# A change to a kernel

A Trainium2 kernel in raw Bass. Each change is traced through the code before it is run; then its result is given, and at the end why.

## The inputs

From the reference program:

~~~python
kernel_name = 'mk_adj_preln_d2_adj_r2_7ee320'
~~~

The reference program's inputs, by name, type and shape:

~~~text
x: float32 [8192, 128]
adj: float32 [8192, 8192]
L0_gnn_W: float32 [128, 128]
L0_gnn_b: float32 [128]
L1_gnn_gcn_w: float32 [128, 128]
L1_gnn_gcn_b: float32 [128]
L1_gnn_ln_g: float32 [128]
L1_gnn_ln_b: float32 [128]
L1_gnn_w_in: float32 [128, 512]
L1_gnn_conv_w: float32 [256, 4]
L1_gnn_conv_b: float32 [256]
L1_gnn_w_xp: float32 [256, 40]
L1_gnn_w_dt: float32 [8, 256]
L1_gnn_b_dt: float32 [256]
L1_gnn_A_log: float32 [256, 16]
L1_gnn_D_skip: float32 [256]
L1_gnn_w_out: float32 [256, 128]
~~~

## The kernel

This version passes the check below. Parts that the changes do not touch are left out, as marked.

~~~python
from contextlib import ExitStack
import concourse.bass as bass
from concourse import mybir
P = 128
N = 8192
F = 128
DI = 256
DS = 16
RANK = 8
HALVES = DI // P
STRIP = 1024
NS = N // STRIP
TPS = STRIP // P
BJ = 256
JT = BJ // P
NB = N // BJ
BPS = STRIP // BJ
# ... lines 18 to 23 stand in the diff
ARENA = 25 * STRIP + T + 8
CPS = STRIP // T
CT = T // P
NBC = 2 * DS
RANKS = NBC
LOW = 2 * NBC
KP = LOW + NBC
KD = KP + RANK
CONV = 4
LN_EPS = 1e-5
DEG_EPS = 1e-9
HSB = 10
# ... lines 36 to 46 stand in the diff
SPARED = 3
F32 = mybir.dt.float32
# ... lines 49 to 55 left out
def chunk_at(g, stage):
    k, n = divmod(g - stage, DS)
    return k if n == 0 and 0 <= k < NCH else None
def build(nc, adj, x, w0t, b0, gcn_w, gcn_b, ln_g, ln_b, w_in, conv_rows, conv_b, w_x, w_dt, b_dt, a_log, d_skip,
# ... lines 60 to 70 left out
    loads += [("C", k, p) for k in (0, 1) for p in pairs_of[k]]
    loads += [("C", k, p) for k in (2, 3) for p in pairs_of[k][BPS // 2:]]
    loads += [("C", k, p) for k in range(4, NCH) for p in pairs_of[k]]
# ... lines 74 to 80 stand in the diff
        slot_of.append(slot)
    adds_at, blocks_at = {}, {}
# ... lines 83 to 91 left out
    adds_per_strip = NB - 1
# ... lines 93 to 95 left out
    for q, (phase, i, _) in enumerate(loads):
# ... lines 97 to 102 left out
    FIRST_SLOT, LAST_SLOT = GCN, DS * (NCH - 1) + STORE + 1
    slots = list(range(FIRST_SLOT - 1, LAST_SLOT))
    products = {g: [] for g in slots}
    units = {k: [(k, p, j) for p in pairs_of[k] for j in range(PJ)] for k in range(NCH)}
    ahead = BPS // 2 * PJ
# ... lines 108 to 127 stand in the diff
    for g in range(FIRST_SLOT, LAST_SLOT):
        for stage, kinds in ((GCN, ["gcn"]), (OUT, ["out"]), (TRANSPOSE, ["tr"]), (XZ, ["xz0"]), (XZ + 1, ["xz1"]),
                             (XZ + 2, ["xz2"]), (XZ + 3, ["xz3"]), (DBC, ["dbc"]), (DT, ["dt0"]),
# ... lines 131 to 134 left out
    misc_at = {key: m for m, key in enumerate(misc)}
    with ExitStack() as ctx:
        def sb(name, shape, dt=F32):
            return ctx.enter_context(nc.sbuf_tensor(name, shape, dt))
        def sem(name):
            return ctx.enter_context(nc.semaphore(name))
        ring = sb("ring", [P, RING, BLOCK])
# ... lines 142 to 147 left out
        adj_parts = nc.alloc_sbuf_tensor_at("adj_parts", [P, 2, 2, STRIP], F32R, offset=arena_offset + 4 * N)
# ... lines 149 to 151 left out
        def work(cols):
            top[0] += cols
            assert top[0] <= ARENA
            return arena[:, top[0] - cols:top[0]]
# ... lines 156 to 158 left out
        rowacc = [work(BLOCK) for _ in range(2)]
        top[0] = after_xs
        s0 = work(STRIP)
# ... lines 162 to 167 stand in the diff
            for d in dims:
                size *= d
            v = work(size)
# ... lines 171 to 173 left out
        s1 = [work2(T) for _ in range(S1B)]
        gbuf = work2(CT, F)
# ... lines 176 to 179 left out
        bcv = work2(T)
# ... lines 181 to 188 left out
        yg = work2(HALVES, T)
        x1t = work2(CT, F)
        parts = [sb(f"parts{i}", [KD, T], F32R) for i in range(2)]
        ident = sb("ident", [P, P])
        pick = sb("pick", [KP, NBC], F32R)
        ones = sb("ones", [P, 1])
# ... lines 195 to 197 left out
        gb_sb = sb("gb_sb", [P, F])
# ... lines 199 to 201 left out
        cols_sb = sb("cols_sb", [P, 3, HALVES])
# ... lines 203 to 209 left out
        stats = sb("stats", [P, TPS, 6])
        mv = sb("mv", [P, TPS, 2])
        base = sb("base", [P, TPS])
        minus_half = sb("minus_half", [P, TPS])
        rstd = sb("rstd", [P, TPS])
        nmr = sb("nmr", [P, TPS])
        ps = ctx.enter_context(nc.psum_tensor("ps", [P, 8, MM], F32))
        acc0 = [ps[:, 0:2, :], ps[:, 2:4, :]]
        ps_deg = ps[:, 4, 0:TPS]
# ... lines 219 to 221 left out
        y_ps = ps[:, 0:2, :]
        misc_ps = ps[:, 7, :]
# ... lines 224 to 230 stand in the diff
        consts_done = sem("consts_done")
        wdt_low = sem("wdt_low")
        wdt_placed = sem("wdt_placed")
        wdt_ready = sem("wdt_ready")
# ... lines 235 to 240 stand in the diff
        base_ready = sem("base_ready")
        pow_done = sem("pow_done")
        norm_ready = sem("norm_ready")
        normed = sem("normed")
        h0_ready = sem("h0_ready")
        part_ready = sem("part_ready")
        layer0_sum = sem("layer0_sum")
# ... lines 248 to 250 left out
        x1_out = [sem(f"x1_out{i}") for i in range(2)]
        l1_staged = sem("l1_staged")
        l1_out = sem("l1_out")
        l1_back = [sem(f"l1_back{i}") for i in range(S1B)]
# ... lines 255 to 260 left out
        pieces_done = sem("pieces_done")
        s1_ready = sem("s1_ready")
# ... lines 263 to 274 stand in the diff
        c_out = sem("c_out")
        c_in = [sem(f"c_in{i}") for i in range(CSB)]
# ... lines 277 to 284 left out
        nsum_done = sem("nsum_done")
        y_free = sem("y_free")
        yg_ready = sem("yg_ready")
        x1t_in = sem("x1t_in")
        out_done = sem("out_done")
        NORM_C = 2 * NS
# ... lines 291 to 293 left out
        def rows(v, n):
            return v.rearrange("p (t f) -> p t f", t=n)
        def halves(v):
# ... lines 297 to 302 stand in the diff
            eng.wait_ge(misc_free, misc_at[kind, k] + 1)
        QUADS = DS // 4
        QUAD_CHUNKS = NCH - SPARED
        def sums(k, n):
            if k < QUAD_CHUNKS:
                return QUADS * k + n // 4 + 1
            return QUADS * QUAD_CHUNKS + DS // 2 * (k - QUAD_CHUNKS) + n // 2 + 1
# ... lines 310 to 321 left out
        def _(sp):
            def load(q):
                _, i, s = loads[q]
                old = last_in_slot[q]
                if old is not None:
                    if old in adds_at:
                        sp.wait_ge(adds_done, adds_at[old])
                    if old in blocks_at:
                        sp.wait_ge(blocks_done, blocks_at[old])
                    if old in pieces_at:
                        sp.wait_ge(lo_ready, pieces_at[old])
                    sp.wait_ge(ring_in[slot_of[q]], 16 * (turn_of[q] - 1))
# ... lines 334 to 343 stand in the diff
                for b in range(BPS):
                    if i:
                        sp.wait_ge(adds_done, adds_per_strip * i)
                        sp.wait_ge(diag_done, i)
                        sp.wait_ge(diag_in[b], 16 * i)
                    sp.dma_start(diag[:, b, :], adj[BPS * i + b, i]).then_inc(diag_in[b], 16)
# ... lines 350 to 352 left out
            q = first_c
            for g in slots:
# ... lines 355 to 360 stand in the diff
                        sp.wait_ge(c_in[pair % CSB], 16 * (pair // CSB))
                    sp.dma_start(csb[pair % CSB], c_dram[k:k + 1, n * T:(n + 2) * T].rearrange("a (n t) -> a n t", n=2)
                                 .to_broadcast([P, 2, T])).then_inc(c_in[pair % CSB], 16)
# ... lines 364 to 368 left out
        def _(pool):
            nc.gpsimd.memset(wdt_sb[:, :], 0.0).then_inc(cleared, 1)
            nc.gpsimd.memset(wx_sb[:, :, RANKS:LOW], 0.0).then_inc(cleared, 1)
# ... lines 372 to 391 stand in the diff
                        pool.wait_ge(dbu_done, DS * (k - 1))
                    pool.wait_ge(dt_ready, k + 1)
                    pool.wait_ge(u_ready, k + 1)
# ... lines 395 to 401 stand in the diff
                    buf = hs[g % HSB]
                    pool.wait_ge(state_saved, g + 1)
                    pool.wait_ge(c_in[g // 2 % CSB], 16 * (g // (2 * CSB) + 1))
                    c_row = csb[g // 2 % CSB][:, g % 2:g % 2 + 1, :].to_broadcast([P, HALVES, T])
                    nc.gpsimd.tensor_tensor(buf, buf, c_row, ALU.mult).then_inc(mult_done, 1)
                    k, n = divmod(g, DS)
                    if k < QUAD_CHUNKS and n % 4 == 2 and n >= 6:
# ... lines 409 to 411 left out
                        nc.gpsimd.tensor_tensor(first, first, second, ALU.add).then_inc(quad_done, 1)
# ... lines 413 to 425 left out
        def _(dve):
            steps = [0]
            def step(ins):
                steps[0] += 1
                ins.then_inc(dve_step, 1)
                dve.wait_ge(dve_step, steps[0])
            powers = [0]
            def tile_stats(tiles, first=0):
                for t, v in enumerate(tiles, first):
                    ins = nc.vector.bn_stats(stats[:, t, :], v)
                return ins
# ... lines 437 to 451 stand in the diff
                for r, c in ((0, 0), (RANKS, 0), (LOW, LOW)):
                    nc.vector.tensor_copy(pick[r:r + NBC, :], ident[r:r + NBC, c:c + NBC])
                ranks = slice(RANKS, RANKS + RANK)
                step(nc.vector.tensor_copy(wdt_parts[ranks, :], wdt_sb[ranks, :]))
                nc.vector.tensor_tensor(l1_stage[ranks, 0:DI], wdt_sb[ranks, :], wdt_parts[ranks, :].bitcast(F32),
                                        ALU.subtract).then_inc(wdt_low, 1)
# ... lines 458 to 467 left out
            def scale_h0(i):
                dve.wait_ge(pow_done, powers[0])
                deg = dcol[:, i * TPS:(i + 1) * TPS]
                nc.vector.tensor_copy(deg, rstd[:, :]).then_inc(norm_ready, 1)
                dve.wait_ge(norm_ready, powers[0])
                hv = rows(h0[:, i * STRIP:(i + 1) * STRIP], TPS)
                nc.vector.tensor_tensor(hv, hv, deg.unsqueeze(2).to_broadcast([P, TPS, F]),
                                        ALU.mult).then_inc(h0_ready, 1)
            total_adds = 0
            for i in range(NS):
                order = [("ring", load_at["A", i, s]) for s in pass_a_order(i)] + [("diag", b) for b in range(BPS)]
                def arrived(where):
# ... lines 480 to 486 stand in the diff
                    dve.wait_ge(fold_done, i - 1)
                acc = rowacc[i % 2]
                first, second = arrived(order[0]), arrived(order[1])
                total_adds += 1
                nc.vector.tensor_tensor(acc, first, second, ALU.add).then_inc(adds_done, 1)
                for n, where in enumerate(order[2:]):
# ... lines 493 to 496 left out
                    if n == 4:
                        if i == 1:
                            constants()
                        if i == 2:
                            dve.wait_ge(wdt_placed, 16)
                            nc.vector.tensor_copy(wdt_parts[:, :], wdt_sb[0:KD, :]).then_inc(wdt_ready, 1)
                        dve.wait_ge(xs_in[i % 2], 16 * (i // 2 + 1))
# ... lines 504 to 515 stand in the diff
                buf, blk = r % 2, r // JT
                if a == 0:
                    s = loads[q][2]
                    dve.wait_ge(h_hi_ready, 2 * (blk + 1))
                    for layer, h in enumerate((h0, h1)):
                        nc.vector.tensor_tensor(h_parts[:, blk % 2, layer, 1, :],
                                                h[:, JT * s * F:JT * (s + 1) * F],
# ... lines 523 to 529 stand in the diff
                if stage == 0 and n:
                    dve.wait_ge(layer0_sum, n)
# ... lines 532 to 544 left out
                if stage == 3:
                    dve.wait_ge(xs_in[n % 2], 16 * (NS // 2 + n // 2 + 1))
                    if n >= 2:
                        dve.wait_ge(x1_out[n % 2], 16 * (n // 2))
                    if n:
                        dve.wait_ge(normed, NS + n)
# ... lines 551 to 553 left out
                tiles = [tile_of(x1[n % 2], t) for t in range(TPS)]
                if stage == 4:
# ... lines 556 to 564 stand in the diff
                strip_pieces = [(load_at["B", i, s], a) for s in reversed(range(BPS * (i + 1), NB)) for a in range(JT)]
                for m, (q, a) in enumerate(strip_pieces):
                    if r >= 2:
                        dve.wait_ge(pieces_done, r - 1)
# ... lines 569 to 575 stand in the diff
                    if handover[k] != g:
# ... lines 577 to 584 stand in the diff
                        nc.vector.tensor_copy(s1[k % S1B], sums_in).then_inc(s1_ready, 1)
                if 0 <= g < NCH * DS:
                    k, n = divmod(g, DS)
# ... lines 588 to 590 left out
                    if g:
                        dve.wait_ge(scan_done, 2 * g - 1)
# ... lines 593 to 598 stand in the diff
                    if g >= HSB:
                        k_old, n_old = divmod(g - HSB, DS)
                        if k_old < QUAD_CHUNKS and n_old % 4:
                            dve.wait_ge(quad_done, (g - HSB) // 4 + 1)
                        else:
                            dve.wait_ge(nsum_done, sums(k_old, n_old))
                    dve.wait_ge(dbu_done, g + 1)
# ... lines 606 to 653 stand in the diff
                        last = nc.tensor.matmul(acc[:, c, :], tile_of(h, JT * s + a),
                                                blk[:, (c * JT + a) * MM:(c * JT + a + 1) * MM],
                                                start=start and a == 0, stop=stop and a == JT - 1)
                return last
            pe.wait_ge(consts_done, 3)
            def diagonal(i):
                pe.wait_ge(h0_ready, i + 1)
                for b in range(BPS):
                    pe.wait_ge(diag_in[b], 16 * (i + 1))
# ... lines 663 to 676 stand in the diff
                if i >= 2:
                    pe.wait_ge(part_ready, i - 1)
# ... lines 679 to 726 left out
            for n, i in enumerate(reversed(range(NS - 2)), 1):
# ... lines 728 to 730 left out
                for m, (s, a) in enumerate(strip_pieces):
                    start, stop = m == 0, m == len(strip_pieces) - 1
                    pe.wait_ge(hi_ready, r + 1)
                    pe.wait_ge(h_lo_ready, 2 * (r // JT + 1))
                    last = split_product(acc0[i % 2], r, a, 0, start, stop)
                    if stop:
                        last.then_inc(layer0_sum, 1)
                    if start:
                        pe.wait_ge(l1_staged, n)
# ... lines 740 to 742 left out
                        through_w(n, i + 1)
            through_w(NS - 1, 0)
# ... lines 745 to 751 stand in the diff
                            pe.wait_ge(normed, NORM_C - k // 2)
                        else:
                            pe.wait_ge(s1_ready, k - 1)
                    last = nc.tensor.matmul(acc_c[k % 2] if k >= 2 else y_ps[:, k, :], tile_of(h1, PJ * p + j),
                                            blk[:, j * T:(j + 1) * T],
                                            start=first and j == 0, stop=last_p and j == PJ - 1)
                    if j == PJ - 1:
                        last.then_inc(blocks_done, 1)
            def use_misc(key):
                if misc_at[key]:
                    pe.wait_ge(misc_free, misc_at[key])
                return misc_ps
            c_products(products[FIRST_SLOT - 1])
# ... lines 765 to 771 stand in the diff
                    nc.tensor.matmul(b_ps[(g + 1) % 2], pick[:, nn:nn + 1].to_broadcast([KP, P]), pv[0:KP, :],
                                     start=True, stop=True).then_inc(b_ready, 1)
                for n in range(QUADS):
                    k = chunk_at(g, 4 * n + QSUM[n])
# ... lines 776 to 782 stand in the diff
                        last.then_inc(nsum_done, 1)
                G, odd = divmod(g - NSUM, 2)
                if not odd and QUAD_CHUNKS * DS // 2 <= G < NCH * DS // 2:
# ... lines 786 to 792 stand in the diff
                                                    start=pair == 0 and j == 0,
                                                    stop=pair == DS // 2 - 1 and j == 1)
                    last.then_inc(nsum_done, 1)
                k = chunk_at(g, GCN)
                if k is not None:
                    pe.wait_ge(s1_ready, k + 1)
                    m_ps = use_misc(("gcn", k))
                    for t in range(CT):
                        last = nc.tensor.matmul(m_ps[:, t * F:(t + 1) * F], s1[k % S1B][:, t * P:(t + 1) * P],
                                                gw_sb[:, :], start=True, stop=True)
                    last.then_inc(misc_full, 1)
                k = chunk_at(g, OUT)
                if k is not None:
                    pe.wait_ge(yg_ready, k + 1)
                    m_ps = use_misc(("out", k))
                    for t in range(CT):
                        for h in range(HALVES):
                            last = nc.tensor.matmul(m_ps[:, t * F:(t + 1) * F], yg[:, h, t * P:(t + 1) * P],
# ... lines 811 to 819 left out
                for c in range(2 * HALVES):
                    k = chunk_at(g, XZ + c)
                    if k is not None:
                        evacuated(pe, "tr", k)
                        m_ps = use_misc((f"xz{c}", k))
                        if c < HALVES:
                            pe.wait_ge(halo_done, k + 1)
                            pe.wait_ge(w_conv_ready, 1)
                            for tap in range(CONV):
                                last = nc.tensor.matmul(m_ps, w_conv[:, tap, c * P:(c + 1) * P],
                                                        h_t[:, 1 + tap:1 + tap + T],
                                                        start=tap == 0, stop=tap == CONV - 1)
                        else:
                            last = nc.tensor.matmul(m_ps, w_in_sb[:, c * P:(c + 1) * P], h_t[:, CONV:CONV + T],
                                                    start=True, stop=True)
                        last.then_inc(misc_full, 1)
                k = chunk_at(g, DBC)
                if k is not None:
                    pe.wait_ge(u_ready, k + 1)
                    m_ps = use_misc(("dbc", k))
                    for h in range(HALVES):
                        last = nc.tensor.matmul(m_ps[0:KD, :], wx_sb[:, h, :], u[k % 2][:, h, :],
                                                start=h == 0, stop=h == HALVES - 1)
                    last.then_inc(misc_full, 1)
                for h in range(HALVES):
# ... lines 845 to 851 stand in the diff
                c_products(products[g])
        @block.scalar
        def _(act):
# ... lines 855 to 861 left out
            def normalise(src, dst, n, func):
                for t in range(n):
                    last = nc.scalar.activation(dst[t], src[t], func, bias=nmr[:, t:t + 1], scale=rstd[:, t:t + 1])
                last.then_inc(normed, 1)
# ... lines 866 to 896 left out
            def high_part(r, q, a):
                buf, blk = r % 2, r // JT
                if r >= 2:
                    act.wait_ge(pieces_done, r - 1)
                if a == 0:
                    s = loads[q][2]
                    for layer, h in enumerate((h0, h1)):
                        if layer:
                            act.wait_ge(normed, NS + NS - s // BPS)
# ... lines 906 to 912 stand in the diff
                act.wait_ge(norm_ready, 2 * NS + n + 1)
# ... lines 914 to 917 left out
                act.dma_start(x1_dram[:, i * STRIP:(i + 1) * STRIP], x1[n % 2]).then_inc(x1_out[n % 2], 16)
# ... lines 919 to 926 left out
            def move_layer1(n, i):
# ... lines 928 to 936 left out
                act.dma_start(upper1_dram[:, i * STRIP:(i + 1) * STRIP], l1_stage).then_inc(l1_out, 16)
            layer1_input(0)
            r = 0
            for n, i in enumerate(reversed(range(NS - 2)), 1):
                strip_pieces = [(load_at["B", i, s], a) for s in reversed(range(BPS * (i + 1), NB)) for a in range(JT)]
                for m, (q, a) in enumerate(strip_pieces):
# ... lines 943 to 946 left out
                    if m == 7:
# ... lines 948 to 956 stand in the diff
                act.wait_ge(misc_full, misc_at[key] + 1)
                src = misc_of(*key)[0:dst.shape[0], :]
                nc.scalar.activation(dst, src, ACT.Identity if more else ACT.Copy, **more)\
                    .then_inc(misc_free, 1)
            for g in range(FIRST_SLOT, LAST_SLOT):
# ... lines 962 to 966 left out
                if 0 <= g + 2 < NCH * DS:
# ... lines 968 to 970 left out
                    for h in range(HALVES):
# ... lines 972 to 979 stand in the diff
                k = chunk_at(g, LOAD_X1)
                if k is not None:
                    act.wait_ge(out_done, 16 * k)
                    act.dma_start(x1t, rows(x1_dram[:, k * T:(k + 1) * T], CT)).then_inc(x1t_in, 16)
                k = chunk_at(g, BIAS)
# ... lines 985 to 995 stand in the diff
                        evacuated(act, "tr", k - 1)
                        nc.scalar.activation(h_t[:, 1:CONV], h_t[:, T + 1:T + CONV], ACT.Copy).then_inc(halo_done, 1)
# ... lines 998 to 1013 left out
                if k is not None:
                    evacuated(act, "xz1", k)
                    nc.scalar.activation(u[k % 2], cv, ACT.Silu).then_inc(u_ready, 1)
                    evacuated(act, "xz3", k)
# ... lines 1018 to 1029 stand in the diff
                    k = chunk_at(g, DT + h)
                    if k is not None:
                        if k >= 2 and h == 0:
                            act.wait_ge(w_ready, k - 1)
                        evacuate((f"dt{h}", k), dt[k % 2][:, h, :], bias=cols_sb[:, 1, h:h + 1], scale=1.0)
                k = chunk_at(g, SOFTPLUS)
# ... lines 1036 to 1041 stand in the diff
                    act.dma_start(rows(out[:, k * T:(k + 1) * T], CT), x1t).then_inc(out_done, 16)
            act.wait_ge(out_done, 16 * NCH)
# ... lines 1044 to 1083 left out
~~~

## The check

Each version is built for the chip and then run in the instruction-level simulator with its race detector on. The run must end, and the outputs must be finite and agree with the reference within bounds. A version can fail by a data race, a semaphore race, a deadlock, NaN or inf, wrong values, a read of memory that it has not written, or a refusal by the build. The simulator fills memory that was never written with NaN and refuses most reads of bytes that still belong to an earlier tile.

## Change 1, to the kernel above

~~~diff
--- before.py
+++ after.py
@@ -18,6 +18,7 @@
 BLOCK = JT * STRIP
 MM = 512
 RING = 7
+RING_A = RING + 1
 RING_C = 5
 T = 512
 NCH = N // T
@@ -36,11 +37,11 @@
 AHEAD = 12
 KEPT = 1
 DEGREE = 1
-GCN, BIAS, STATS, POWER, NORMALISE = -24, -23, -21, -21, -19
-TRANSPOSE, XZ, SILU, DBC, SPLIT = -13, -12, -7, -6, -5
-DT, SOFTPLUS, WEIGHTED_U = -4, -3, -2
+GCN, BIAS, STATS, AGGREGATE, NORMALISE = -25, -24, -23, -19, -18
+TRANSPOSE, XZ, SILU, DBC, SPLIT = -14, -13, -8, -7, -6
+DT, SOFTPLUS, WEIGHTED_U = -5, -4, -3
 QSUM, NSUM = (9, 9, 9, 7), 6
-LOAD_X1, SKIP, GATE, OUT, RESIDUAL, STORE = 22, 20, 21, 30, 31, 32
+LOAD_X1, SKIP, GATE, OUT, RESIDUAL, STORE = 22, 20, 22, 30, 31, 32
 PJ = 2 * JT
 S1B = 3
 CSB = 3
@@ -74,7 +75,7 @@
     load_at = {key: q for q, key in enumerate(loads)}
     slot_of, turn_of, last_in_slot = [], [], []
     for phase, _, _ in loads:
-        slot = (slot_of[-1] + 1) % (RING_C if phase == "C" else RING) if slot_of else 0
+        slot = (slot_of[-1] + 1) % {"A": RING_A, "B": RING, "C": RING_C}[phase] if slot_of else 0
         earlier = [q for q, other in enumerate(slot_of) if other == slot]
         last_in_slot.append(earlier[-1] if earlier else None)
         turn_of.append(len(earlier) + 1)
@@ -108,20 +109,20 @@
     products[FIRST_SLOT - 1] = units[2][:ahead] + units[3][:ahead] + units[0]
     rest = units[1] + units[2][ahead:] + units[3][ahead:] + [unit for k in range(4, NCH) for unit in units[k]]
     handover = {0: FIRST_SLOT}
-    end = DS * (NCH - 1) + GCN
+    end = DS * (NCH - 1) + GCN - 1
     n, due = 0, 0.0
     for g in range(FIRST_SLOT, end):
-        due += 1 if g < DT else (len(rest) - n - due) / (end - g)
+        due += (len(rest) - n - due) / (end - g) if g > DBC else n < len(units[1])
         while due >= 1 - 1e-6 and n < len(rest):
             k, p, j = rest[n]
             last = (p, j) == (pairs_of[k][-1], PJ - 1)
-            if k > 3 and g < handover.get(k - 2, end) or last and g + 1 < DS * (k - S1B) + GCN + 3:
+            if k > 3 and g < handover.get(k - 2, end) or last and g + 2 < DS * (k - S1B) + GCN + 6:
                 break
             products[g].append(rest[n])
             n, due = n + 1, due - 1
             if last:
-                handover[k] = g + 1
-                assert g + 1 <= DS * k + GCN
+                handover[k] = g + 2
+                assert g + 2 <= DS * k + GCN
     assert n == len(rest)
     block_end = {load_at["C", k, p]: g for g in slots for k, p, _ in products[g]}
     misc = []
@@ -162,6 +163,7 @@
         pre = work(STRIP)
         x1 = [work(STRIP) for _ in range(2)]
         l1_stage = work(STRIP)
+        eighth = work(BLOCK)
         top[0] = 0
         def work2(*dims):
             size = 1
@@ -224,7 +226,7 @@
         b_ps = [ps[:, 6, :], ps[:, 4, :]]
         dbu_ps = [ps[:, 5:7, :], ps[:, 5:3:-1, :]]
         weights_in = sem("weights_in")
-        ring_in = [sem(f"ring_in{i}") for i in range(RING)]
+        ring_in = [sem(f"ring_in{i}") for i in range(RING_A)]
         diag_in = [sem(f"diag_in{i}") for i in range(BPS)]
         xs_in = [sem(f"xs_in{i}") for i in range(2)]
         cleared = sem("cleared")
@@ -235,6 +237,7 @@
         a_done = sem("a_done")
         dve_step = sem("dve_step")
         adds_done = sem("adds_done")
+        rows_summed = sem("rows_summed")
         blocks_done = sem("blocks_done")
         diag_done = sem("diag_done")
         fold_done = sem("fold_done")
@@ -263,12 +266,13 @@
         misc_full = sem("misc_full")
         misc_free = sem("misc_free")
         relu_done = sem("relu_done")
+        stats_done = sem("stats_done")
         halo_done = sem("halo_done")
         w_conv_ready = sem("w_conv_ready")
         u_ready = sem("u_ready")
         sz_ready = sem("sz_ready")
         bc_high = sem("bc_high")
-        parts_ready = sem("parts_ready")
+        c_copied = sem("c_copied")
         dt_ready = sem("dt_ready")
         w_ready = sem("w_ready")
         b_ready = sem("b_ready")
@@ -297,6 +301,8 @@
             return v.rearrange("p (h c) -> p h c", c=MM)
         def piece_of(blk, a):
             return blk.rearrange("p (c a m) -> p a c m", c=CPS, a=JT)[:, a]
+        def slot_block(slot):
+            return ring[:, slot, :] if slot < RING else eighth
         def misc_of(kind, k):
             return misc_ps
         def evacuated(eng, kind, k):
@@ -334,10 +340,10 @@
                 if loads[q][0] == "C":
                     strip, c = divmod(i, CPS)
                     rows_in = adj[2 * s:2 * s + 2, strip, :, c * JT * T:(c + 1) * JT * T]
-                    sp.dma_start(ring[:, slot_of[q], :].rearrange("p (s a) -> p s a", s=2),
+                    sp.dma_start(slot_block(slot_of[q]).rearrange("p (s a) -> p s a", s=2),
                                  rows_in.rearrange("s p a -> p s a")).then_inc(ring_in[slot_of[q]], 16)
                 else:
-                    sp.dma_start(ring[:, slot_of[q], :], adj[s, i]).then_inc(ring_in[slot_of[q]], 16)
+                    sp.dma_start(slot_block(slot_of[q]), adj[s, i]).then_inc(ring_in[slot_of[q]], 16)
             for i in range(NS):
                 for s in pass_a_order(i):
                     load(load_at["A", i, s])
@@ -355,6 +361,8 @@
                 pair = (g + 4) // 2
                 if g % 2 == 0 and 0 <= pair < NCH * DS // 2:
                     k, n = divmod(2 * pair, DS)
+                    if pair == 0:
+                        sp.wait_ge(s1_ready, 2)
                     sp.wait_ge(c_out, 16 * (k + 1))
                     if pair >= CSB:
                         sp.wait_ge(mult_done, 2 * (pair - CSB) + 2)
@@ -372,20 +380,29 @@
             nc.gpsimd.memset(ones[:, :], 1.0).then_inc(consts_done, 1)
             nc.gpsimd.memset(minus_half[:, :], -0.5).then_inc(consts_done, 1)
             nc.gpsimd.memset(state[:, :, :], 0.0).then_inc(consts_done, 1)
-            def power(m, cols):
+            def norm_scale(m, cols):
                 pool.wait_ge(base_ready, m + 1)
-                if m == 0:
-                    pool.wait_ge(consts_done, 3)
-                else:
+                if m:
                     pool.wait_ge(norm_ready, m)
-                nc.gpsimd.tensor_tensor(rstd[:, 0:cols], base[:, 0:cols], minus_half[:, 0:cols],
-                                        ALU.pow).then_inc(pow_done, 1)
-            for m in range(3 * NS):
-                power(m, TPS)
+                nc.gpsimd.tensor_scalar(rstd[:, 0:cols], mv[:, 0:cols, 1], LN_EPS, -0.5, ALU.add, ALU.pow)\
+                    .then_inc(pow_done, 1)
+                pool.wait_ge(pow_done, m + 1)
+                nc.gpsimd.scalar_tensor_tensor(nmr[:, 0:cols], mv[:, 0:cols, 0], -1.0, rstd[:, 0:cols],
+                                               ALU.mult, ALU.mult).then_inc(norm_ready, 1)
+            def degree_scale(m):
+                pool.wait_ge(base_ready, m + 1)
+                pool.wait_ge(consts_done, 3)
+                pool.wait_ge(norm_ready, m)
+                nc.gpsimd.tensor_tensor(rstd[:, :], base[:, :], minus_half[:, :], ALU.pow).then_inc(pow_done, 1)
+            for i in range(NS):
+                norm_scale(2 * i, TPS)
+                degree_scale(2 * i + 1)
+            for n in range(NS):
+                norm_scale(2 * NS + n, TPS)
             for g in range(FIRST_SLOT, LAST_SLOT):
-                normed_chunk = chunk_at(g, POWER)
-                if normed_chunk is not None:
-                    power(3 * NS + normed_chunk, CT)
+                k = chunk_at(g, AGGREGATE)
+                if k is not None:
+                    norm_scale(3 * NS + k, CT)
                 k = chunk_at(g, WEIGHTED_U)
                 if k is not None:
                     if k >= 2:
@@ -395,7 +412,7 @@
                     nc.gpsimd.tensor_tensor(w[k % 2], dt[k % 2], u[k % 2], ALU.mult).then_inc(w_ready, 1)
                 k = chunk_at(g, GATE)
                 if k is not None:
-                    pool.wait_ge(y_free, k + 1)
+                    pool.wait_ge(y_free, HALVES * (k + 1))
                     pool.wait_ge(sz_ready, k + 1)
                     nc.gpsimd.tensor_tensor(yg, yg, sz[k % 2], ALU.mult).then_inc(yg_ready, 1)
                 if 0 <= g < NCH * DS:
@@ -437,15 +454,14 @@
             def norm_stats(tiles, taken=0):
                 n = len(tiles)
                 step(tile_stats(tiles[taken:], taken))
+                aggregate(n)
+            def aggregate(n):
+                if powers[0]:
+                    dve.wait_ge(norm_ready, powers[0])
                 for t in range(n):
                     ins = nc.vector.bn_aggr(mv[:, t, :], stats[:, t, :])
-                step(ins)
+                ins.then_inc(base_ready, 1)
                 powers[0] += 1
-                nc.vector.tensor_scalar(base[:, 0:n], mv[:, 0:n, 1], LN_EPS, None, ALU.add).then_inc(base_ready, 1)
-            def norm_bias(n):
-                dve.wait_ge(pow_done, powers[0])
-                nc.vector.scalar_tensor_tensor(nmr[:, 0:n], mv[:, 0:n, 0], -1.0, rstd[:, 0:n],
-                                               ALU.mult, ALU.mult).then_inc(norm_ready, 1)
             def constants():
                 dve.wait_ge(weights_in, 16 * n_weights)
                 dve.wait_ge(consts_done, 3)
@@ -480,7 +496,7 @@
                     kind, q = where
                     if kind == "ring":
                         dve.wait_ge(ring_in[slot_of[q]], 16 * turn_of[q])
-                        return ring[:, slot_of[q], :]
+                        return slot_block(slot_of[q])
                     dve.wait_ge(diag_in[q], 16 * (i + 1))
                     return diag[:, q, :]
                 if i >= 2:
@@ -504,12 +520,12 @@
                         if i:
                             dve.wait_ge(normed, i)
                         norm_stats([tile_of(xs[i % 2], t) for t in range(TPS)])
-                    if n == 6:
-                        norm_bias(TPS)
                     v = arrived(where)
                     dve.wait_ge(adds_done, total_adds)
                     total_adds += 1
                     nc.vector.tensor_tensor(acc, acc, v, ALU.add).then_inc(adds_done, 1)
+                dve.wait_ge(adds_done, total_adds)
+                nc.vector.tensor_tensor(piece_of(acc, 0), piece_of(acc, 0), piece_of(acc, 1), ALU.add).then_inc(rows_summed, 1)
             degree_base(NS - 1)
             scale_h0(NS - 1)
             def low_part(r, q, a):
@@ -523,7 +539,7 @@
                                                 h_parts[:, blk % 2, layer, 0, :].bitcast(F32), ALU.subtract)\
                             .then_inc(h_lo_ready, 1)
                 dve.wait_ge(hi_ready, r + 1)
-                nc.vector.tensor_tensor(halves(adj_parts[:, buf, 1, :]), piece_of(ring[:, slot_of[q], :], a),
+                nc.vector.tensor_tensor(halves(adj_parts[:, buf, 1, :]), piece_of(slot_block(slot_of[q]), a),
                                         halves(adj_parts[:, buf, 0, :].bitcast(F32)), ALU.subtract).then_inc(lo_ready, 1)
             def complete(n, stage):
                 i = NS - 1 - n
@@ -556,9 +572,7 @@
                     tile_stats(tiles[:TPS // 2])
                 if stage == 5:
                     norm_stats(tiles, TPS // 2)
-                if stage == 6:
-                    norm_bias(TPS)
-            for stage in range(7):
+            for stage in range(6):
                 complete(0, stage)
             r = 0
             for n, i in enumerate(reversed(range(NS - 2)), 1):
@@ -569,7 +583,7 @@
                     low_part(r, q, a)
                     r += 1
                     complete(n, m)
-            for stage in range(7):
+            for stage in range(6):
                 complete(NS - 1, stage)
             for g in range(FIRST_SLOT, LAST_SLOT):
                 for k in range(NCH):
@@ -577,8 +591,12 @@
                         continue
                     dve.wait_ge(blocks_done, blocks_at[load_at["C", k, pairs_of[k][-1]]])
                     sums_in = acc_c[k % 2] if k >= 2 else y_ps[:, k, :]
-                    if k < CPS * (NS - 1):
-                        dve.wait_ge(l1_back[k % S1B], 16 * (k // S1B + 1))
+                    if k < CPS:
+                        dve.wait_ge(l1_staged, NS - 1)
+                        nc.vector.tensor_tensor(s1[k % S1B], sums_in, l1_stage[:, k * T:(k + 1) * T], ALU.add)\
+                            .then_inc(s1_ready, 1)
+                    elif k < CPS * (NS - 1):
+                        dve.wait_ge(l1_back[k % S1B], 16 * ((k - CPS) // S1B + 1))
                         nc.vector.tensor_tensor(s1[k % S1B], sums_in, s1[k % S1B], ALU.add).then_inc(s1_ready, 1)
                     else:
                         dve.wait_ge(misc_full, misc_at["gcn", k - S1B] + 1)
@@ -593,6 +611,51 @@
                     nc.vector.tensor_tensor(dbu_ps[g % 2], w[k % 2],
                                             b_ps[g % 2].unsqueeze(1).to_broadcast([P, HALVES, T]), ALU.mult)\
                         .then_inc(dbu_done, 1)
+                k = chunk_at(g, BIAS)
+                if k is not None:
+                    dve.wait_ge(misc_full, misc_at["gcn", k] + 1)
+                    if k:
+                        dve.wait_ge(misc_full, misc_at["tr", k - 1] + 1)
+                    nc.vector.tensor_tensor(gbuf, rows(misc_of("gcn", k), CT),
+                                            gb_sb[:, :].unsqueeze(1).to_broadcast([P, CT, F]), ALU.add)\
+                        .then_inc(misc_free, 1)
+                for t in range(CT):
+                    k = chunk_at(g, STATS + t)
+                    if k is not None:
+                        if t == 0:
+                            dve.wait_ge(normed, NORM_C + k)
+                            dve.wait_ge(relu_done, k + 1)
+                        ins = nc.vector.bn_stats(stats[:, t, :], gbuf[:, t, :])
+                        if t == CT - 1:
+                            ins.then_inc(stats_done, 1)
+                k = chunk_at(g, AGGREGATE)
+                if k is not None:
+                    dve.wait_ge(stats_done, k + 1)
+                    aggregate(CT)
+                k = chunk_at(g, SPLIT)
+                if k is not None:
+                    dve.wait_ge(bc_high, k + 1)
+                    low = parts[k % 2][LOW:KD, :]
+                    nc.vector.tensor_tensor(low, misc_of("dbc", k)[LOW:KD, :], low.bitcast(F32), ALU.subtract)\
+                        .then_inc(misc_free, 1)
+                for h in range(HALVES):
+                    k = chunk_at(g, SKIP + h)
+                    if k is None:
+                        continue
+                    if h == 0:
+                        dve.wait_ge(nsum_done, sums(k, DS - 1))
+                        if k:
+                            dve.wait_ge(misc_full, misc_at["out", k - 1] + 1)
+                    nc.vector.scalar_tensor_tensor(yg[:, h, :], u[k % 2][:, h, :], cols_sb[:, 2, h:h + 1],
+                                                   y_ps[:, h, :], ALU.mult, ALU.add).then_inc(y_free, 1)
+                k = chunk_at(g, RESIDUAL)
+                if k is not None:
+                    dve.wait_ge(misc_full, misc_at["out", k] + 1)
+                    dve.wait_ge(x1t_in, 16 * (k + 1))
+                    nc.vector.tensor_tensor(x1t, rows(misc_of("out", k), CT), x1t, ALU.add)\
+                        .then_inc(misc_free, 1)
+                if 0 <= g < NCH * DS:
+                    k, n = divmod(g, DS)
                     dve.wait_ge(da_ready, g + 1)
                     if k:
                         dve.wait_ge(state_saved, g - DS + 1)
@@ -606,48 +669,11 @@
                     for h in range(HALVES):
                         nc.vector.tensor_tensor_scan(hs[g % HSB][:, h, :], da[g % 3][:, h, :], dbu_ps[g % 2][:, h, :],
                                                      state[:, h, n:n + 1], ALU.mult, ALU.add).then_inc(scan_done, 1)
-                k = chunk_at(g, BIAS)
-                if k is not None:
-                    dve.wait_ge(misc_full, misc_at["gcn", k] + 1)
-                    if k:
-                        dve.wait_ge(misc_full, misc_at["tr", k - 1] + 1)
-                    nc.vector.tensor_tensor(gbuf, rows(misc_of("gcn", k), CT),
-                                            gb_sb[:, :].unsqueeze(1).to_broadcast([P, CT, F]), ALU.add)\
-                        .then_inc(misc_free, 1)
-                k = chunk_at(g, STATS)
-                if k is not None:
-                    dve.wait_ge(normed, NORM_C + k)
-                    dve.wait_ge(relu_done, k + 1)
-                    norm_stats([gbuf[:, t, :] for t in range(CT)])
-                k = chunk_at(g, NORMALISE)
-                if k is not None:
-                    norm_bias(CT)
-                k = chunk_at(g, SPLIT)
-                if k is not None:
-                    dve.wait_ge(bc_high, k + 1)
-                    low = parts[k % 2][LOW:KD, :]
-                    nc.vector.tensor_tensor(low, bcv[LOW:KD, :], low.bitcast(F32), ALU.subtract)\
-                        .then_inc(parts_ready, 1)
-                k = chunk_at(g, SKIP)
-                if k is not None:
-                    dve.wait_ge(nsum_done, sums(k, DS - 1))
-                    if k:
-                        dve.wait_ge(misc_full, misc_at["out", k - 1] + 1)
-                    for h in range(HALVES):
-                        ins = nc.vector.scalar_tensor_tensor(yg[:, h, :], u[k % 2][:, h, :], cols_sb[:, 2, h:h + 1],
-                                                             y_ps[:, h, :], ALU.mult, ALU.add)
-                    ins.then_inc(y_free, 1)
-                k = chunk_at(g, RESIDUAL)
-                if k is not None:
-                    dve.wait_ge(misc_full, misc_at["out", k] + 1)
-                    dve.wait_ge(x1t_in, 16 * (k + 1))
-                    nc.vector.tensor_tensor(x1t, rows(misc_of("out", k), CT), x1t, ALU.add)\
-                        .then_inc(misc_free, 1)
         @block.tensor
         def _(pe):
             def arrived(q):
                 pe.wait_ge(ring_in[slot_of[q]], 16 * turn_of[q])
-                return ring[:, slot_of[q], :]
+                return slot_block(slot_of[q])
             def product(acc, h, s, blk, start, stop):
                 for a in range(JT):
                     for c in range(STRIP // MM):
@@ -663,14 +689,13 @@
                     last = product(acc0[i % 2], h0, BPS * i + b, diag[:, b, :], i == 0 and b == 0, b == BPS - 1)
                 last.then_inc(diag_done, 1)
             def fold(i):
-                pe.wait_ge(adds_done, adds_per_strip * (i + 1))
+                pe.wait_ge(rows_summed, i + 1)
                 if i:
                     pe.wait_ge(h0_ready, i)
                 for t in range(TPS):
-                    for a in range(JT):
-                        col = (t // CT * JT + a) * MM + t % CT * P
-                        last = nc.tensor.matmul(ps_deg[:, t:t + 1], rowacc[i % 2][:, col:col + P], ones[:, :],
-                                                start=a == 0, stop=a == JT - 1)
+                    col = t // CT * JT * MM + t % CT * P
+                    last = nc.tensor.matmul(ps_deg[:, t:t + 1], rowacc[i % 2][:, col:col + P], ones[:, :],
+                                            start=True, stop=True)
                 last.then_inc(fold_done, 1)
             for i in range(NS):
                 lower = [s for s in pass_a_order(i) if s < BPS * i]
@@ -745,7 +770,7 @@
             def c_products(mms):
                 for k, p, j in mms:
                     q = load_at["C", k, p]
-                    blk = arrived(q) if j == 0 else ring[:, slot_of[q], :]
+                    blk = arrived(q) if j == 0 else slot_block(slot_of[q])
                     first, last_p = p == pairs_of[k][0], p == pairs_of[k][-1]
                     if first and j == 0:
                         if k <= 3:
@@ -765,7 +790,7 @@
             for g in range(FIRST_SLOT, LAST_SLOT):
                 if 0 <= g + 1 < NCH * DS:
                     kk, nn = divmod(g + 1, DS)
-                    pe.wait_ge(parts_ready, kk + 1)
+                    evacuated(pe, "dbc", kk)
                     if g + 1 >= 2:
                         pe.wait_ge(scan_done, HALVES * g)
                     pv = parts[kk % 2]
@@ -776,7 +801,7 @@
                     if k is not None and k < QUAD_CHUNKS:
                         pe.wait_ge(quad_done, QUADS * k + n + 1)
                         if n == 0 and k:
-                            pe.wait_ge(y_free, k)
+                            pe.wait_ge(y_free, HALVES * k)
                         for h in range(HALVES):
                             last = nc.tensor.matmul(y_ps[:, h, :], ident[:, :], hs[(DS * k + 4 * n) % HSB][:, h, :],
                                                     start=n == 0, stop=n == QUADS - 1)
@@ -786,7 +811,7 @@
                     pair = G % (DS // 2)
                     pe.wait_ge(mult_done, 2 * G + 2)
                     if pair == 0:
-                        pe.wait_ge(y_free, G // (DS // 2))
+                        pe.wait_ge(y_free, HALVES * (G // (DS // 2)))
                     for j in range(2):
                         for h in range(HALVES):
                             last = nc.tensor.matmul(y_ps[:, h, :], ident[:, :], hs[(2 * G + j) % HSB][:, h, :],
@@ -845,7 +870,7 @@
                     k = chunk_at(g, DT + h)
                     if k is not None:
                         pe.wait_ge(wdt_ready, 1)
-                        pe.wait_ge(parts_ready, k + 1)
+                        evacuated(pe, "dbc", k)
                         m_ps = use_misc((f"dt{h}", k))
                         nc.tensor.matmul(m_ps, wdt_parts[:, h * P:(h + 1) * P], parts[k % 2][:, :],
                                          start=True, stop=True).then_inc(misc_full, 1)
@@ -906,7 +931,7 @@
                         nc.scalar.activation(h_parts[:, blk % 2, layer, 0, :], h[:, JT * s * F:JT * (s + 1) * F],
                                              ACT.Copy).then_inc(h_hi_ready, 1)
                     act.wait_ge(ring_in[slot_of[q]], 16 * turn_of[q])
-                nc.scalar.activation(halves(adj_parts[:, buf, 0, :]), piece_of(ring[:, slot_of[q], :], a),
+                nc.scalar.activation(halves(adj_parts[:, buf, 0, :]), piece_of(slot_block(slot_of[q]), a),
                                      ACT.Copy).then_inc(hi_ready, 1)
             def layer1_input(n):
                 i = NS - 1 - n
@@ -948,9 +973,6 @@
                         layer1_input(n)
             move_layer1(NS - 2, 0)
             layer1_input(NS - 1)
-            for b in range(2):
-                act.wait_ge(x1_out[b], 16 * NS // 2)
-            act.wait_ge(l1_out, 16 * (NS - 1))
             act.wait_ge(w_done, NS)
             act.wait_ge(normed, NORM_C)
             def evacuate(key, dst, **more):
@@ -972,8 +994,12 @@
                         last = nc.scalar.activation(da[(g + 2) % 3][:, h, :], dt[k % 2][:, h, :], ACT.Exp,
                                                     scale=a_sb[:, h, n:n + 1])
                     last.then_inc(da_ready, 1)
-                for k in range(CPS * (NS - 1)):
-                    if max(handover[k] - 2, FIRST_SLOT) == g:
+                if g == TRANSPOSE:
+                    for b in range(2):
+                        act.wait_ge(x1_out[b], 16 * NS // 2)
+                    act.wait_ge(l1_out, 16 * (NS - 1))
+                for k in range(CPS, CPS * (NS - 1)):
+                    if max(handover[k] - 4, TRANSPOSE) == g:
                         if k >= S1B:
                             act.wait_ge(misc_full, misc_at["gcn", k - S1B] + 1)
                         act.dma_start(s1[k % S1B], upper1_dram[:, k * T:(k + 1) * T]).then_inc(l1_back[k % S1B], 16)
@@ -985,11 +1011,6 @@
                 if k is not None:
                     evacuated(act, "gcn", k)
                     nc.scalar.activation(gbuf, gbuf, ACT.Relu).then_inc(relu_done, 1)
-                k = chunk_at(g, NORMALISE)
-                if k is not None:
-                    act.wait_ge(norm_ready, 3 * NS + k + 1)
-                    g4 = [gbuf[:, t, :] for t in range(CT)]
-                    normalise(g4, g4, CT, ACT.Identity)
                 k = chunk_at(g, TRANSPOSE)
                 if k is not None:
                     if k:
@@ -1018,12 +1039,14 @@
                     nc.scalar.activation(sz[k % 2], sz[k % 2], ACT.Silu).then_inc(sz_ready, 1)
                 k = chunk_at(g, DBC)
                 if k is not None:
+                    act.wait_ge(misc_full, misc_at["dbc", k] + 1)
                     if k:
-                        act.wait_ge(parts_ready, k)
+                        evacuated(act, "dbc", k - 1)
                         act.wait_ge(c_out, 16 * k)
-                    evacuate(("dbc", k), bcv[0:KD, :])
-                    evacuated(act, "dbc", k)
-                    nc.scalar.activation(parts[k % 2][:, :], bcv[0:KD, :], ACT.Copy).then_inc(bc_high, 1)
+                    nc.scalar.activation(parts[k % 2][:, :], misc_of("dbc", k)[0:KD, :], ACT.Copy).then_inc(bc_high, 1)
+                    nc.scalar.activation(bcv[0:2 * DS, :], misc_of("dbc", k)[0:2 * DS, :], ACT.Copy)\
+                        .then_inc(c_copied, 1)
+                    act.wait_ge(c_copied, k + 1)
                     act.dma_start(c_dram[k:k + 1, :].rearrange("a (n t) -> (a n) t", n=DS), bcv[DS:2 * DS, :])\
                         .then_inc(c_out, 16)
                 for h in range(HALVES):
@@ -1036,6 +1059,11 @@
                 if k is not None:
                     evacuated(act, "dt1", k)
                     nc.scalar.activation(dt[k % 2], dt[k % 2], ACT.Softplus).then_inc(dt_ready, 1)
+                k = chunk_at(g, NORMALISE)
+                if k is not None:
+                    act.wait_ge(norm_ready, 3 * NS + k + 1)
+                    g4 = [gbuf[:, t, :] for t in range(CT)]
+                    normalise(g4, g4, CT, ACT.Identity)
                 k = chunk_at(g, STORE)
                 if k is not None:
                     evacuated(act, "out", k)
~~~

### Trace

1. The hunks in order.
- RING_A = 8. The slot schedule is moved: GCN -25, BIAS -24, STATS -23, AGGREGATE -19, NORMALISE -18, TRANSPOSE -14, XZ -13, SILU -8, DBC -7, SPLIT -6, DT -5, SOFTPLUS -4, WEIGHTED_U -3, GATE 22.
- Slots are taken modulo 8 in phase A. The `products` pacing changes and `handover` becomes g + 2.
- `eighth = work(BLOCK)`, an eighth `ring_in` semaphore and `slot_block`.
- New semaphores are `rows_summed`, `stats_done` and `c_copied`; `parts_ready` goes.
- SP: pair 0 of `csb` waits `s1_ready` 2.
- Pool: `norm_scale`/`degree_scale` compute rstd and nmr. GATE waits `y_free` at two per chunk.
- DVE: `aggregate` replaces `norm_bias`; a row-sum add on `rowacc` appears; s1 of chunks 0 and 1 reads `l1_stage`; the misc work moves ahead of the scan; SPLIT reads PSUM; SKIP is one half per slot.
- PE: the fold halves its matmuls, and `parts_ready` waits become `evacuated(.., "dbc", k)`.
- ACT: the x1_out and l1_out waits move to g == TRANSPOSE, l1_back starts at k = 2, DBC reads `misc_ps` twice, and NORMALISE moves to the end of the slot.

2. Eighth slot. BLOCK is 2048 columns. `eighth` follows s0, pre, x1 twice and `l1_stage`, so it starts 5 * 1024 past `after_xs`. `rowacc` covers only 4096 columns from `after_xs`, so the two do not meet. Going from slot 7 in A to B gives 8 % 7 = 1, and `last_in_slot` is found from the list. The base of `after_xs` is left out, so the total against ARENA = 26120 cannot be formed.

3. Row sums. `piece_of(acc, 0)` is [P, 2, 512], at columns 0..511 and 1024..1535. The fold reads `col = t // CT * JT * MM + t % CT * P`: t = 0 gives 0, t = 3 gives 384, t = 4 gives 1024, t = 7 gives 1408. That covers exactly the summed piece. The add follows `dve.wait_ge(adds_done, total_adds)`, and PE waits `rows_summed` i + 1. Rewriting the buffer waits `fold_done, i - 1` from i = 2. This closes.

4. Normalisation. Can Pool overwrite rstd or nmr under ACT in pass A? `norm_scale(2i)` waits `base_ready`, which DVE posts after `dve.wait_ge(normed, i)`. The mv rewrite is held by `dve.wait_ge(norm_ready, powers[0])`. The nmr instruction waits `pow_done, m + 1`. `norm_ready` now has two incrementers, Pool for norms and DVE in `scale_h0`; DVE's increment waits on `pow_done` from `degree_scale`, which itself waits `norm_ready, m`, so the increments are serial. The body of `degree_base` is left out. In phase C the four bn_stats sit in slots -23..-20, `stats_done` is waited at -19, and the next chunk starts with `normed, NORM_C + k`. This closes on the printed lines.

5. s1 and l1_back. Chunks 0 and 1 read `l1_stage[:, 0:512]` and `[:, 512:1024]` after `l1_staged` reaches NS - 1 = 7. For k = 2, 3, 4 the count is 16 on slots 2, 0, 1; k = 5 gives 32 on slot 2. The ACT loop starts at CPS = 2, so the counts agree. The reload precedes the handover by four slots, and the handover is held to at least DS * (k - 3) + GCN + 6, two slots beyond gcn k - 3. This closes.

6. SKIP, GATE and the reordered DVE slot. For a late chunk the last pair sum is at PE slot 16k + 20, and PE first waits `scan_done` 2 * (16k + 20), met by DVE slot 16k + 19. DVE SKIP at 16k + 20 stands before its own scan, so there is no cycle. Half 1 goes at +21, Pool's gate at +22, and PE's next y start at 16(k + 1) + 6 = +22, with `HALVES * (k + 1)` posted by then. Whatever guards `u` on ACT is left out.

7. The misc bank. Modulo 16 the uses fall at tr 2, xz 3..6, gcn 7, dbc 9, dt 11 and 12, out 14. Each use waits `misc_free` for all earlier ones. The question is whether the one increment for a use covers all its readers. For dbc the readers are now three:
- ACT: `nc.scalar.activation(parts[k % 2][:, :], misc_of("dbc", k)[0:KD, :], ACT.Copy).then_inc(bc_high, 1)`
- ACT: `nc.scalar.activation(bcv[0:2 * DS, :], misc_of("dbc", k)[0:2 * DS, :], ACT.Copy).then_inc(c_copied, 1)`
- DVE: SPLIT on `misc_of("dbc", k)[LOW:KD, :]`, which posts `misc_free`.

SPLIT waits only `bc_high, k + 1`, so its `misc_free` says the first ACT read and the DVE read are done. It says nothing about the second ACT read.

8. Do those reads collide with each other? The second ACT copy covers partitions 0..31, quadrant 0 of bank 7; SPLIT covers 64..103, quadrants 2 and 3. The Trainium skill's PSUM page says different quadrants of one bank may be accessed together. That pair closes, and the operands of SPLIT (one PSUM, one SBUF) are legal.

9. The next writer is dt0 on PE: `evacuated(pe, "dbc", k)`, then `use_misc`, then a matmul into all 128 partitions of `misc_ps`, bytes 0..31 of the partition range included. Take k = 0. ACT issues both copies at g = -7. DVE at g = -6 waits `bc_high` 1, subtracts and posts `misc_free`. PE at g = -5 waits `wdt_ready` and that count, then writes. `c_copied` is waited in one place only, `act.wait_ge(c_copied, k + 1)`, on ACT itself.

10. Could some other chain order the second copy before dt0? At k = 0 there are no scans, da, mult or b products before g = -5; the products there wait `normed` counts that ACT posts before the copy. For k = 5, dt0 is at g = 75. PE's `scan_done` 150 needs scan 74, whose da was issued by ACT at slot 72, one slot before DBC at 73. Pair and quad sums use older products still. `c_out` is waited by SP for the next chunk's `csb`, which nothing at slot 75 needs. No printed line gives an edge from the second copy to PE.

11. How tight is it? ACT starts the second copy about when SPLIT starts, so the read may well finish first in time and the values come out right. Order is still not given, and the PSUM page asks that accesses by bank and quadrant be guarded by semaphores. A race detector that follows semaphores meets the unordered write on the first chunk.

12. Remaining places. `csb` pair 0 is guarded by `s1_ready` 2. The old `parts` readers now wait `misc_free` from SPLIT, which comes after `low` is written, so that closes. `bcv` is rewritten only after `c_out, 16 * k`.

13. Weighing. Deadlock, counts and the new norm chain close on what is printed; the arena total and `u`'s guard stay open. The fault met first, on every chunk, is ACT's `bcv` read of `misc_ps` rows 0..31 against PE's dt0 matmul into the same bank, with `misc_free` posted after `bc_high` instead of `c_copied`. The forecast is a data race.

Verdict before the run: it fails with a data race (chance of passing: 17 in 100).

### Result

The version was refused by the build.

~~~text
AssertionError: tensor_scalar on nc.gpsimd: op0=add and op1=pow must each be one of bypass, add, subtract, mult, max, min, is_equal, is_gt, is_ge, is_le, is_lt, the Pool engine's TENSOR_SCALAR op set (neuron-cc: NCC_IXCG966 "Instruction engine check failed (Pool)"; a bit-vector op pair is a Vector-engine-only form there, NCC_IBIR766). not_equal and the bit-vector ops run on nc.vector.tensor_scalar; divide, pow, mod and abs_max on neither engine's tensor_scalar
  line 1109, in kernel: build(nc, out=out, **args)
  line 376, in build: @block.gpsimd
  line 398, in _: norm_scale(2 * i, TPS)
  line 387, in norm_scale: nc.gpsimd.tensor_scalar(rstd[:, 0:cols], mv[:, 0:cols, 1], LN_EPS, -0.5, ALU.add, ALU.pow)\
~~~

## Trying a fix

The build refuses `norm_scale(2 * i, TPS)`: its `nc.gpsimd.tensor_scalar` takes op0=add and op1=pow, and pow is outside Pool's TENSOR_SCALAR set. Change 1 fused two steps there; before it, DVE added `LN_EPS` and Pool used `tensor_tensor` with `ALU.pow`. A repair can split them again, here on Pool. `base` is also written by DVE's `degree_base`, left out, whose waits are not seen here. `rstd` already has the needed guards. The pow needs `minus_half`, hence `consts_done`, and a counted wait on the add. `scalar_tensor_tensor` appears on Pool only in this function, so its product is formed from `tensor_scalar` mult and `tensor_tensor` as well. Separately, steps 7 to 11 found SPLIT freeing the bank without waiting on `c_copied`; that wait is added.

~~~diff
--- before.py
+++ after.py
@@ -268,4 +268,5 @@
         relu_done = sem("relu_done")
         stats_done = sem("stats_done")
+        norm_terms = sem("norm_terms")
         halo_done = sem("halo_done")
         w_conv_ready = sem("w_conv_ready")
@@ -381,13 +382,19 @@
             nc.gpsimd.memset(minus_half[:, :], -0.5).then_inc(consts_done, 1)
             nc.gpsimd.memset(state[:, :, :], 0.0).then_inc(consts_done, 1)
+            terms = [0]
             def norm_scale(m, cols):
                 pool.wait_ge(base_ready, m + 1)
+                pool.wait_ge(consts_done, 3)
                 if m:
                     pool.wait_ge(norm_ready, m)
-                nc.gpsimd.tensor_scalar(rstd[:, 0:cols], mv[:, 0:cols, 1], LN_EPS, -0.5, ALU.add, ALU.pow)\
-                    .then_inc(pow_done, 1)
+                terms[0] += 2
+                nc.gpsimd.tensor_scalar(rstd[:, 0:cols], mv[:, 0:cols, 1], LN_EPS, None, ALU.add).then_inc(norm_terms, 1)
+                nc.gpsimd.tensor_scalar(nmr[:, 0:cols], mv[:, 0:cols, 0], -1.0, None, ALU.mult).then_inc(norm_terms, 1)
+                pool.wait_ge(norm_terms, terms[0])
+                nc.gpsimd.tensor_tensor(rstd[:, 0:cols], rstd[:, 0:cols], minus_half[:, 0:cols],
+                                        ALU.pow).then_inc(pow_done, 1)
                 pool.wait_ge(pow_done, m + 1)
-                nc.gpsimd.scalar_tensor_tensor(nmr[:, 0:cols], mv[:, 0:cols, 0], -1.0, rstd[:, 0:cols],
-                                               ALU.mult, ALU.mult).then_inc(norm_ready, 1)
+                nc.gpsimd.tensor_tensor(nmr[:, 0:cols], nmr[:, 0:cols], rstd[:, 0:cols],
+                                        ALU.mult).then_inc(norm_ready, 1)
             def degree_scale(m):
                 pool.wait_ge(base_ready, m + 1)
@@ -636,4 +643,5 @@
                 if k is not None:
                     dve.wait_ge(bc_high, k + 1)
+                    dve.wait_ge(c_copied, k + 1)
                     low = parts[k % 2][LOW:KD, :]
                     nc.vector.tensor_tensor(low, misc_of("dbc", k)[LOW:KD, :], low.bitcast(F32), ALU.subtract)\
~~~

Pool now runs add and mult through `tensor_scalar` and pow through `tensor_tensor`, the form the earlier version used. `norm_terms` rises by two per norm, while `pow_done` and `norm_ready` keep their counts. The `c_copied` wait orders the second bank reader before `misc_free`, and ACT can reach it without SPLIT of that chunk. The refusal stopped the build early, so the arena total, left-out guards of `u` and overlaid buffers remain the risk. Chance of passing: 66 in 100.

The patched version deadlocked.

~~~text
DeadlockException: Deadlock detected!
simulate(): machine quiescent with 17 timeline(s) still parked — deadlock:
  Core 0: PL waits for ACT, ACT waits for PL.
  Core 0: PL is stuck at I-2511 (EventSemaphore, just before kernel.py:430): state_saved (Sem175) is 21 and must be >= 22. ACT I-17155 (Activation, kernel.py:995) would add 1, but comes 2 instructions after I-17152, where ACT is stuck; 234 more instructions would add to it.
  Core 0: ACT is stuck at I-17152 (EventSemaphore, just before kernel.py:989): yg_ready (Sem182) is 0 and must be >= 1. PL I-2515 (TensorTensor, kernel.py:424) would add 1, but comes 3 instructions after I-2511, where PL is stuck; 15 more instructions would add to it.
[cut]
~~~

### A second try, on top of the first

The refusal is gone; a deadlock that it hid now shows. Pool at I-2511 waits `state_saved` 22 for its mult at g = 21. ACT, which would supply that two instructions later, waits `yg_ready` 1. The wait's line is left out; likely it guards `sz[0]` before chunk 2 evacuates xz2. Change 1 moved XZ to -13, so that evacuation falls at 32 - 13 + 2 = 21; it was 22. It also moved chunk 0's GATE from 21 to 22, behind Pool's mult of slot 21. Each engine thus waits for an instruction behind the other's wait. Step 6 checked GATE against SKIP only. The repair must put GATE before that mult: slot 21, where Pool tests GATE first. Moving XZ instead would undo the shifted chain.

~~~diff
--- before.py
+++ after.py
@@ -42,5 +42,5 @@
 DT, SOFTPLUS, WEIGHTED_U = -5, -4, -3
 QSUM, NSUM = (9, 9, 9, 7), 6
-LOAD_X1, SKIP, GATE, OUT, RESIDUAL, STORE = 22, 20, 22, 30, 31, 32
+LOAD_X1, SKIP, GATE, OUT, RESIDUAL, STORE = 22, 20, 21, 30, 31, 32
 PJ = 2 * JT
 S1B = 3
~~~

At slot 21 Pool reaches GATE after mult 20, whose `state_saved` 21 has already arrived. GATE needs `y_free` 2, posted by DVE's second SKIP half at slot 21, ahead of that slot's `da_ready` wait and scan; that half needs no later ACT or Pool work on the printed lines. `yg_ready` 1 then frees ACT, and the same holds for later chunks. No count changes. The remaining risk is a race in overlaid buffers, or another hidden wait. Chance of passing: 73 in 100.

The patched version passed the check.

The pass confirms that moving GATE back to 21 clears the deadlock; the patched version was not run on a chip. It cures the refusal for the check and keeps the norm work on Pool, but gives up the fused forms and the one-slot later GATE. The `c_copied` wait, never tested alone, also orders SPLIT after the `bcv` copy, though only dt0's write needs that. That the left-out `yg_ready` wait guards `sz` was a guess, and the waits of `degree_base` on `base` were not seen.

## Why change 1 failed

The first rule is the build's: an ALU op is legal per instruction and engine, and Pool's `tensor_scalar` has no `pow`. Before the change DVE added `LN_EPS` into `base`, and Pool took the power by `tensor_tensor` against `minus_half`, the form that `degree_scale` kept. Whether Pool's `scalar_tensor_tensor` would have been refused too was not run.

The second fault shows once the program is built. Each engine passes its waits in program order, so two engines deadlock when each stands at a wait whose increment lies behind the other's wait. Before the change, the gate of chunk k stood at Pool slot 16k + 21, one slot ahead of ACT's xz2 evacuation of chunk k + 2 at 16k + 22. The change moved each by one slot in opposite directions and reversed that order. ACT's xz2 evacuation stands in left-out lines, as does its `yg_ready` wait; its slot is inferred from `XZ`, and the counts in the message fit it.

On a chip. The build refuses this version, so no program exists and nothing reaches a chip.

The trace in hindsight. Step 4 went wrong. It followed the semaphores of `norm_scale` and closed "on the printed lines" without testing the new Pool ops. It did not ask whether an op that Pool's `tensor_tensor` takes is also legal in its `tensor_scalar`. The removed lines hinted otherwise: the old code formed this power from a separate DVE add and a Pool `tensor_tensor` against `minus_half`. The exact op set is not printed in the code.

Step 6 followed GATE back to SKIP but not forward to what ACT needs from `yg_ready`, so it missed the deadlock, and step 13's claim that deadlock closes is false. The `yg_ready` wait itself is left out, but the move of XZ against GATE was printed.

Steps 7 to 11 named another fault, dt0 overwriting `misc_ps` while ACT's copy into `bcv` is unordered. On the printed lines that gap is real. The patched version closes it through SPLIT's wait on `c_copied`; its detection was not run. Step 13 called that read "the fault met first" and forecast a data race; the refusal comes first, so the kind of failure was wrong.

Step 9's "bytes 0..31 of the partition range" should read partitions 0..31. In step 5, "two slots beyond gcn k - 3" fits the reload; the handover bound `GCN + 6` is six slots beyond.

To carry over. When a change puts an ALU op into another instruction or onto another engine, check the op against that instruction's own op set on that engine; `pow` accepted in Pool's `tensor_tensor` does not make it legal in `tensor_scalar`. When a change shifts a slot schedule, check each moved instruction on every engine against what waits for it as well as against what it waits for.
